# A change to a kernel

A Trainium2 kernel in Tile for eight cores. Each change is traced through the code before it is run; then its result is given, and at the end why.

## The inputs

From the reference program:

~~~python
kernel_name = 'mk_seq_preln_d2_jaxref_r4_8cdb87'
~~~

The reference program's inputs, by name, type and shape, before any split over the cores:

~~~text
L0_attn_hidden_states: bfloat16 [4, 512, 512]
L0_attn_Wi: bfloat16 [512, 512]
L0_attn_Wf: bfloat16 [512, 512]
L0_attn_Wg: bfloat16 [512, 512]
L0_attn_g_norm_weight: bfloat16 [512]
L0_attn_Wo: bfloat16 [512, 512]
L0_ffn_w_gate: bfloat16 [2048, 512]
L0_ffn_w_up: bfloat16 [2048, 512]
L0_ffn_w_down: bfloat16 [512, 2048]
L1_attn_Wqkv: bfloat16 [512, 3072]
L1_attn_Wo: bfloat16 [2048, 512]
L1_ffn_W: bfloat16 [512, 512]
L1_ffn_b: bfloat16 [512]
L1_ffn_lora_A: bfloat16 [8, 16, 512]
L1_ffn_lora_B: bfloat16 [8, 512, 16]
L1_ffn_gate_w: bfloat16 [8, 512]
L1_ffn_gate_b: bfloat16 [8]
~~~

## The kernel

This version passes the check below.

~~~python
from contextlib import ExitStack
import ml_dtypes
import numpy as np
import concourse.bass as bass
from concourse import mybir
from concourse.libnrt import PhysicalAddress, get_dma_mask_from_physical, logical_to_physical_core_id
BF = mybir.dt.bfloat16
F32 = mybir.dt.float32
U32 = mybir.dt.uint32
ACT = mybir.ActivationFunctionType
ALU = mybir.AluOpType
AX = mybir.AxisListType
NPBF = ml_dtypes.bfloat16
ALL8 = ("core_a", "core_b", "hbm")
def input_shard_spec():
    return {
        "L0_attn_hidden_states": (("core_a", "core_b"), None, None),
        "L0_attn_Wi": ("hbm", None),
        "L0_attn_Wf": ("hbm", None),
        "L0_attn_Wg": ("hbm", None),
        "L0_attn_g_norm_weight": ("hbm",),
        "L0_ffn_w_gate": (ALL8, None),
        "L0_ffn_w_up": (ALL8, None),
        "L0_ffn_w_down": (None, ALL8),
        "L1_attn_Wo": ("hbm", None),
        "L1_ffn_W": (ALL8, None),
        "L1_ffn_lora_A": (ALL8, None, None),
        "L1_ffn_gate_w": (ALL8, None),
        "L1_ffn_lora_B": (None, ALL8, None),
    }
def _rope_tables():
    half = 64
    fr = 1.0 / 10000.0 ** (np.arange(0, 128, 2, dtype=np.float32) / 128.0)
    ang = np.arange(512, dtype=np.float32)[:, None] * fr[None, :]
    cos, sin = np.cos(ang).T, np.sin(ang).T
    c = np.concatenate([cos, cos], 0)
    s = np.concatenate([sin, -sin], 0)
    sc = 128.0 ** -0.5
    t = np.stack([c * sc, s * sc, c, s, -s * sc, -s], 1)
    t = t.reshape(128, 6, 2, 1, 256)
    return np.ascontiguousarray(t.reshape(128, 6 * 512)).astype(NPBF)
def kernel(tc, ins, outs):
    nc = tc.nc
    out = outs[0]
    pid = nc.partition_id()
    par = pid % 2
    PSUM = bass.MemoryType.PSUM
    identc = nc.inline_tensor(np.eye(128, dtype=NPBF), name="identc")
    maskc = nc.inline_tensor((np.triu(np.ones((128, 128)), 1) * -2.3819763e38).astype(NPBF), name="maskc")
    ropec = nc.inline_tensor(_rope_tables(), name="ropec")
    iotac = nc.inline_tensor(np.tile(np.arange(8, dtype=np.float32), (128, 1)), name="iotac")
    with tc.tile_pool(name="sb", bufs=1) as sb, tc.tile_pool(name="wk", bufs=2) as wk, \
            tc.tile_pool(name="ps", bufs=1, space=PSUM) as ps, ExitStack() as manual:
        manual.enter_context(tc.manual_schedule(engines={mybir.EngineType.PE, mybir.EngineType.Activation,
                                                         mybir.EngineType.DVE, mybir.EngineType.Pool}))
        def T(name, shape, dt=BF, tag=None):
            return sb.tile(shape, dt, name=name, **({"tag": tag, "bufs": 1} if tag else {}))
        cnt = [0]
        def W(tag, shape, dt=BF, bufs=2):
            cnt[0] += 1
            return wk.tile(shape, dt, name=f"{tag}_{cnt[0]}", tag=tag, bufs=bufs)
        def P(tag, shape=(128, 512), dt=F32):
            cnt[0] += 1
            return ps.tile(list(shape), dt, name=f"p{tag}{cnt[0]}", tag=tag, bufs={"t": 2, "s": 4, "m": 2}[tag])
        def PB(tag="t"):
            return P(tag, (128, 8, 128), BF)
        vcopy, acopy = nc.vector.tensor_copy, nc.scalar.copy
        flat = lambda a: a.rearrange("p a b -> p (a b)")
        gA = T("gA", [128, 8, 1024])
        uA = T("uA", [128, 8, 1024])
        dA = T("dA", [128, 8, 1088])
        lA = T("lA", [128, 8, 324])
        rsq = T("rsq", [128, 4], F32)
        rh = [T(f"rh{eb}", [128, 256]) for eb in range(2)]
        xf = [T(f"xf{j}", [128, 2, 4, 128]) for j in range(2)]
        r1 = [T(f"r1_{j}", [128, 512]) for j in range(2)]
        fall = [T(f"fall{j}", [128, 8, 512]) for j in range(2)]
        shared = [gA[:], uA[:], dA[:], lA[:], rsq[:], rh[0][:], rh[1][:], xf[0][:], xf[1][:], r1[0][:], r1[1][:], fall[0][:], fall[1][:]]
        xt = T("xt", [128, 4, 512])
        xv = ins["L0_attn_hidden_states"][0].rearrange("(t p) d -> p t d", p=128)
        ident = T("ident", [128, 128])
        nc.sync.dma_start(out=xt[:, 0:2, :], in_=xv[:, 0:2, :])
        nc.scalar.dma_start(out=xt[:, 2:4, :], in_=xv[:, 2:4, :])
        nc.sync.dma_start(out=ident[:], in_=identc[:, :])
        gate_on = [None]
        def after(d):
            if gate_on[0] is not None:
                tc.add_manual_dep(d.ins, gate_on[0], mybir.DependencyInfo(mybir.DependencyClass.Sync, mybir.DependencyReason.DATA),
                                  reason="keeps the DMA engines free for the gather")
        def load(name, n, key, eng=None, tag=None):
            t = T(name, [128, n, ins[key].shape[1]], tag=tag)
            after((eng or nc.sync).dma_start(out=t[:], in_=ins[key].rearrange("(t p) d -> p t d", p=128)))
            return t
        wf = load("wf", 2, "L0_attn_Wf", tag="a0")
        wi = load("wi", 2, "L0_attn_Wi", tag="a1")
        wg = load("wg", 2, "L0_attn_Wg", tag="a2")
        fg = load("fg", 2, "L0_ffn_w_gate", tag="a3")
        other = 1 - par
        wov = ins["L0_attn_Wo"].rearrange("(t p) e -> p t e", p=128)
        wo = T("wo", [128, 4, 256], tag="ao0")
        nc.sync.dma_start(out=wo[:], in_=wov[:, :, bass.ds(par * 256, 256)])
        fu = load("fu", 2, "L0_ffn_w_up", tag="a4")
        wo2 = W("xb", [128, 4, 256])
        nc.sync.dma_start(out=wo2[:], in_=wov[:, :, bass.ds(other * 256, 256)])
        fd = load("fd", 4, "L0_ffn_w_down", tag="ao1")
        lb = T("lb", [64, 8, 16])
        nc.sync.dma_start(out=lb[:], in_=ins["L1_ffn_lora_B"].rearrange("e o r -> o e r"))
        pk = T("pk", [81, 512])
        nc.sync.dma_start(out=pk[0:64, :], in_=ins["L1_ffn_W"][:, :])
        nc.sync.dma_start(out=pk[64:80, :], in_=ins["L1_ffn_lora_A"][0])
        nc.sync.dma_start(out=pk[80:81, :], in_=ins["L1_ffn_gate_w"][:, :])
        gwb = T("gwb", [128, 2])
        nc.sync.dma_start(out=gwb[:], in_=ins["L0_attn_g_norm_weight"].rearrange("(b p) -> p b", p=128))
        warm = T("warm", [128, 512], tag="d0")
        act0 = T("act0", [128, 2])
        nc.vector.memset(warm[:], 0.0)
        nc.scalar.activation(act0[:, 0:1], warm[:, 0:1], ACT.Silu)
        nh = T("nh", [128, 4], F32)
        ones = T("ones", [128, 1])
        onesq = T("onesq", [128, 128])
        mn512 = T("mn512", [128, 128])
        nc.gpsimd.memset(nh[:], -0.5)
        nc.gpsimd.memset(ones[:], 1.0)
        nc.gpsimd.memset(onesq[:], 1.0)
        nc.gpsimd.memset(mn512[:], -1.0 / 512)
        idx = [T(f"idx{k}", [128, 2]) for k in range(2)]
        nc.scalar.copy(idx[0][:, bass.ds(par, 1)], warm[:, 0:1])
        nc.vector.tensor_copy(idx[1][:, bass.ds(par, 1)], warm[:, 0:1])
        wm = P("m")
        for k in range(8):
            nc.tensor.matmul(wm[:], warm[:, bass.ds(par * 128, 128)] if k == 3 else warm[:, 0:128], warm[:], start=True, stop=True)
        def TW(src, rows, cols, tag="s"):
            p = PB(tag)
            for c in range(cols):
                for r in range(rows):
                    nc.tensor.transpose(p[:, c * rows + r, :], src[:, r, c * 128:(c + 1) * 128], ident[:])
            return flat(p[:])
        lastx = [None]
        def TX(src, tag="t"):
            p = PB(tag)
            for d in range(4):
                lastx[0] = nc.tensor.transpose(p[:, d, :], src[:, d * 128:(d + 1) * 128], ident[:]).ins.name
            return p[:, 0:4, :]
        last_ve = [None]
        def rstd(mv, n):
            ve = W("ve", [128, n], F32)
            rs = W("rs", [128, n], F32)
            last_ve[0] = nc.vector.tensor_scalar(ve[:], mv[:, :, 1], 1e-5, None, ALU.add).ins.name
            nc.gpsimd.tensor_tensor(rs[:], ve[:], nh[:, 0:n], ALU.pow)
            return rs
        def bn(st, mv, t, src):
            nc.vector.bn_stats(st[:, t, :], src)
            nc.vector.bn_aggr(mv[:, t, :], st[:, t, :])
        def center(src, mv, rs, t):
            xn = W("xn", [128, 512], bufs=4)
            nc.vector.tensor_scalar(xn[:], src, mv[:, t, 0:1], rs[:, t:t + 1], ALU.subtract, ALU.mult)
            return xn
        with tc.collective(replica_groups=[list(range(8))], shared_outs=shared, sems=17) as cc:
            def send(fn):
                for arm in tc.SwitchCoreId([mybir.EngineType.Pool], n=128):
                    me = int(arm)
                    lg = arm.logical
                    r = lg % 8
                    pp = logical_to_physical_core_id(lg - r + (r ^ 1), arm.node_id_4, trn_type="TRN2")
                    pa = PhysicalAddress.from_phys(pp)
                    mask_ = get_dma_mask_from_physical(me, pp)
                    for s, dst, src in fn(r % 2):
                        cc.remote_dma(dst, src, remote_sem=cc.sems[s], pid=pa.pnc, routing_id=pa.rid, dma_engine_mask=mask_)
                return fn, bin(mask_).count("1")
            def wait(h, ns=None):
                fn, n = h
                for s, dst, src in fn(0):
                    cc.wait_inc(cc.sems[s], n, acquire=[dst], expected_ns=ns)
            def pair(fn, ns=None):
                wait(send(fn), ns)
            def gather(dst, src, s):
                inc = cc.remote_dma_broadcast_einops(dst[:], src[:], remote_sem=cc.sems[s], repeat="R p f -> S p R f")
                cc.wait_inc(cc.sems[s], inc, acquire=[dst[:]])
            xnT = T("xnT", [128, 4, 512], tag="b")
            w0T = T("w0T", [128, 4, 1024], tag="c")
            wfT, wiT, wgT = (w0T[:, k, :].rearrange("p (a b) -> p a b", a=4) for k in range(3))
            woT = w0T[:, 3, :].rearrange("p (a b) -> p a b", a=2)
            gmine = T("gmine", [128, 1024], tag="e0")
            umine = T("umine", [128, 1024], tag="ao2")
            dmine = T("dmine", [128, 1088], tag="ao3")
            st01, st23 = (W("st", [128, 2, 6], F32) for _ in range(2))
            mv01, mv23 = (W("mv", [128, 2, 2], F32) for _ in range(2))
            nc.vector.bn_stats(st01[:, 0, :], xt[:, 0, :])
            nc.vector.bn_stats(st01[:, 1, :], xt[:, 1, :])
            nc.vector.bn_stats(st23[:, 0, :], xt[:, 2, :])
            nc.vector.bn_aggr(mv01[:, 0, :], st01[:, 0, :])
            nc.vector.bn_aggr(mv01[:, 1, :], st01[:, 1, :])
            nc.vector.bn_stats(st23[:, 1, :], xt[:, 3, :])
            rs01 = rstd(mv01, 2)
            nc.vector.bn_aggr(mv23[:, 0, :], st23[:, 0, :])
            nc.vector.bn_aggr(mv23[:, 1, :], st23[:, 1, :])
            identf = T("identf", [128, 128], F32)
            rs23 = rstd(mv23, 2)
            p = TW(wf, 2, 4)
            acopy(w0T[:, 0, :], p)
            xn0 = center(xt[:, 0, :], mv01, rs01, 0)
            xn1 = center(xt[:, 1, :], mv01, rs01, 1)
            p = TW(wi, 2, 4)
            acopy(w0T[:, 1, :], p)
            p = TW(wg, 2, 4)
            acopy(w0T[:, 2, :], p)
            pa0 = TX(xn0)
            pa1 = TX(xn1)
            vcopy(xnT[:, :, 0:128], pa0)
            xn2 = center(xt[:, 2, :], mv23, rs23, 0)
            vcopy(xnT[:, :, 128:256], pa1)
            xn3 = center(xt[:, 3, :], mv23, rs23, 1)
            p = TW(fg, 2, 4)
            acopy(gmine[:], p)
            gather(gA, gmine, 0)
            pw = P("m")
            def wmean(m, src):
                for e in range(2):
                    for t in range(4):
                        nc.tensor.matmul(m[:, e:e + 1], src[:, t, e * 128:(e + 1) * 128], mn512[:, 0:1], start=t == 0, stop=t == 3)
            pwo = TW(wo, 4, 2)
            pa2 = TX(xn2)
            vcopy(xnT[:, :, 256:384], pa2)
            wmean(pw, wo)
            nwf = T("nwf", [128, 4], F32)
            nwb = T("nwb", [128, 4])
            acopy(nwf[:, 0:2], pw[:, 0:2])
            gw = T("gw", [128, 2], F32)
            nc.gpsimd.tensor_copy(gw[:], gwb[:])
            nc.gpsimd.tensor_copy(identf[:], ident[:])
            mown = T("mown", [128, 2], F32)
            acopy(mown[:, 0:1], mv01[:, bass.ds(par, 1), 0])
            acopy(mown[:, 1:2], mv23[:, bass.ds(par, 1), 0])
            def proj(wT, eb, tag, m=None, lo=0, hi=512):
                m = m or P(tag)
                for d in range(4):
                    nc.tensor.matmul(m[:, lo:hi], wT[:, d, eb * 128:(eb + 1) * 128], xnT[:, d, lo:hi], start=d == 0, stop=d == 3)
                return m
            hT = [T(f"hT{eb}", [128, 512]) for eb in range(2)]
            sq = T("sq", [128, 2, 512], tag="d0")
            so = T("so", [128, 2, 512], tag="d1")
            th, gate, si, nb, o2 = ([W(n, [128, 512], d) for _ in range(2)] for n, d in
                                    (("PTq", F32), ("pbs", F32), ("si", BF), ("PTs", F32), ("pb", F32)))
            def gates(eb, mf):
                nc.scalar.activation(th[eb][:], mf[:], ACT.Tanh, scale=0.5)
                nc.gpsimd.tensor_scalar(gate[eb][:], th[eb][:], 0.5, 0.5, ALU.mult, ALU.add)
            def scan(eb):
                nc.vector.scalar_tensor_tensor(nb[eb][:], th[eb][:], 1.0, si[eb][:], ALU.subtract, ALU.mult)
                nc.vector.tensor_tensor_scan(o2[eb][:], gate[eb][:], nb[eb][:], 0.0, ALU.mult, ALU.subtract)
            pa3 = TX(xn3)
            vcopy(xnT[:, :, 384:512], pa3)
            mf0 = proj(wfT, 0, "m", None, 0, 256)
            proj(wfT, 0, "m", mf0, 256, 512)
            for e in range(2):
                nc.vector.tensor_scalar(woT[:, e, :], pwo[:, e * 512:(e + 1) * 512], nwf[:, e:e + 1], None, ALU.add)
            xown = [xt[:, bass.ds(par + 2 * j, 1), :].squeeze(1) for j in range(2)]
            xc = [W("t1", [128, 512]) for _ in range(2)]
            for j in range(2):
                nc.vector.tensor_scalar(xc[j][:], xown[j], mown[:, j:j + 1], None, ALU.subtract)
            gates(0, mf0)
            mi0 = proj(wiT, 0, "m")
            nc.scalar.activation(si[0][:], mi0[:], ACT.Silu)
            mf1 = proj(wfT, 1, "m")
            gates(1, mf1)
            scan(0)
            mi1 = proj(wiT, 1, "m")
            nc.scalar.activation(si[1][:], mi1[:], ACT.Silu)
            nc.scalar.activation(so[:, 0, :], o2[0][:], ACT.Silu, scale=0.5)
            mg0 = proj(wgT, 0, "s")
            scan(1)
            nc.scalar.activation(sq[:, 0, :], mg0[:], ACT.Square)
            mg1 = proj(wgT, 1, "s")
            def hmul(eb, mg):
                for j in range(2):
                    c = slice(j * 256, j * 256 + 256)
                    n = lambda a: a.rearrange("p (q t) -> p q t", q=2)
                    nc.vector.scalar_tensor_tensor(hT[eb][:].rearrange("p (q t) -> p q t", q=2)[:, :, j * 128:(j + 1) * 128],
                                                   n(mg[:, c]), gw[:, eb:eb + 1], n(so[:, eb, c]), ALU.mult, ALU.mult)
            hmul(0, mg0)
            nc.scalar.activation(sq[:, 1, :], mg1[:], ACT.Square)
            nc.scalar.activation(so[:, 1, :], o2[1][:], ACT.Silu, scale=0.5)
            pfu = TW(fu, 2, 4, "t")
            msq = P("m")
            wmean(msq[:, 8:10], wo2)
            for t in range(4):
                for eb in range(2):
                    nc.tensor.matmul(msq[:, t:t + 1], sq[:, eb, t * 128:(t + 1) * 128], ones[:], start=eb == 0, stop=eb == 1)
            ssq = T("ssq", [128, 4], F32)
            acopy(ssq[:], msq[:, 0:4])
            hsq = send(lambda q: [(1, rsq[:], ssq[:])])
            hh = [send(lambda q: [(2, rh[0][:], hT[0][:, (1 - q) * 256:(2 - q) * 256])])]
            acopy(nwf[:, 2:4], msq[:, 8:10])
            pwo2 = TW(wo2, 4, 2, "t")
            woT2 = W("xa", [128, 2, 512])
            for e in range(2):
                nc.scalar.activation(woT2[:, e, :], pwo2[:, e * 512:(e + 1) * 512], ACT.Identity, bias=nwf[:, 2 + e:3 + e])
            po = [P("m") for _ in range(2)]
            def wo0(eb, j):
                nc.tensor.matmul(po[j][:], hT[eb][:, bass.ds(par * 256 + j * 128, 128)], woT[:, eb, :], start=eb == 0, stop=False)
            for j in range(2):
                wo0(0, j)
            hmul(1, mg1)
            hh.append(send(lambda q: [(3, rh[1][:], hT[1][:, (1 - q) * 256:(2 - q) * 256])]))
            vcopy(umine[:], pfu)
            for j in range(2):
                wo0(1, j)
            wait(hsq)
            tot = T("tot", [128, 2], F32)
            rms = T("rms", [128, 2], F32)
            own2 = lambda a: a[:].rearrange("p (j q) -> p j q", q=2)[:, :, bass.ds(par, 1)].squeeze(2)
            nc.vector.tensor_tensor(tot[:], own2(ssq), own2(rsq), ALU.add)
            nc.vector.tensor_scalar(tot[:], tot[:], 1.0 / 512, 1e-5, ALU.mult, ALU.add)
            nc.gpsimd.tensor_tensor(rms[:], tot[:], nh[:, 0:2], ALU.pow)
            wait(hh[0])
            wait(hh[1])
            for eb in range(2):
                for j in range(2):
                    nc.tensor.matmul(po[j][:], rh[eb][:, j * 128:(j + 1) * 128], woT2[:, eb, :], start=False, stop=eb == 1)
            pkT = PB("s")
            for d in range(4):
                nc.tensor.transpose(pkT[:, d, 0:81], pk[:, d * 128:(d + 1) * 128], ident[0:81, 0:81])
            nc.tensor.transpose(pkT[:, 4, 0:64], lb[:].rearrange("o e r -> o (e r)"), ident[0:64, 0:64])
            pkm = T("pkm", [128, 4, 81])
            acopy(pkm[:], pkT[:, 0:4, 0:81])
            nc.scalar.mul(nwb[:], nwf[:], -1.0)
            x1h = [W("t2", [128, 512]) for _ in range(2)]
            for j in range(2):
                nc.vector.scalar_tensor_tensor(x1h[j][:], po[j][:], rms[:, j:j + 1], xc[j][:], ALU.mult, ALU.add)
            gather(uA, umine, 12)
            x1T = T("x1T", [128, 4, 256], tag="e0")
            pfd = PB("s")
            def fdT(c):
                for t in range(4):
                    nc.tensor.transpose(pfd[:, c * 4 + t, :], fd[:, t, c * 128:(c + 1) * 128], ident[:])
            fdT(0)
            p = TX(x1h[0])
            acopy(x1T[:, :, 0:128], p)
            fdT(1)
            vcopy(dmine[:, 0:1024], flat(pfd[:]))
            vcopy(dmine[:, 1024:1088], pkT[:, 4, 0:64])
            gather(dA, dmine, 13)
            pmean = P("s")
            for j in range(2):
                for k in range(4):
                    src = hT[k][:, bass.ds(par * 256 + j * 128, 128)] if k < 2 else rh[k - 2][:, j * 128:(j + 1) * 128]
                    nc.tensor.matmul(pmean[:, 96 + j:97 + j], src, nwb[:, k:k + 1], start=k == 0, stop=k == 3)
            p = TX(x1h[1])
            acopy(x1T[:, :, 128:256], p)
            for d in range(4):
                nc.tensor.matmul(pmean[:, 0:81], mn512[:], pkm[:, d, :], start=d == 0, stop=d == 3)
            st1 = W("st", [128, 2, 6], F32)
            mv1 = W("mv1", [128, 2, 2], F32)
            rs1 = T("rs1", [128, 2], F32)
            ve1 = W("ve", [128, 2], F32)
            for j in range(2):
                nc.vector.bn_stats(st1[:, j, :], x1h[j][:])
            for j in range(2):
                nc.vector.bn_aggr(mv1[:, j, :], st1[:, j, :])
            pmine = T("pmine", [128, 324])
            nc.vector.tensor_scalar(ve1[:], mv1[:, :, 1], 1e-5, None, ALU.add)
            nc.gpsimd.tensor_tensor(rs1[:], ve1[:], nh[:, 0:2], ALU.pow)
            nc.vector.tensor_tensor(pmine[:].rearrange("p (a b) -> p a b", a=4), pkm[:],
                                    pmean[:, 0:81].unsqueeze(1).to_broadcast([128, 4, 81]), ALU.add)
            rpm = T("rpm", [128, 2], F32)
            nc.vector.tensor_tensor(rpm[:], pmean[:, 96:98], rms[:], ALU.mult)
            gather(lA, pmine, 14)
            gate_on[0] = cc.last_trigger.ins.name
            x1 = [T(f"x1b{j}", [128, 512], F32) for j in range(2)]
            iota = T("iota", [128, 8], F32)
            after(nc.sync.dma_start(out=iota[:], in_=iotac[:, :]))
            qkv = T("qkv", [128, 4, 1536])
            wq = ins["L1_attn_Wqkv"].rearrange("(t p) c -> p t c", p=128)
            after(nc.sync.dma_start(out=qkv[:, :, 1024:1280], in_=wq[:, :, bass.ds(par * 256 + 2048, 256)]))
            after(nc.sync.dma_start(out=qkv[:, :, 0:1024], in_=wq[:, :, bass.ds(par * 1024, 1024)]))
            after(nc.sync.dma_start(out=qkv[:, :, 1280:1536], in_=wq[:, :, bass.ds(par * 256 + 2560, 256)]))
            mask = T("mask", [128, 128])
            after(nc.sync.dma_start(out=mask[:], in_=maskc[:, :]))
            gbb = T("gbb", [128, 8])
            after(nc.sync.dma_start(out=gbb[:], in_=ins["L1_ffn_gate_b"][:].partition_broadcast(128)))
            bb = T("bb", [128, 512])
            after(nc.sync.dma_start(out=bb[:], in_=ins["L1_ffn_b"][:].partition_broadcast(128)))
            aT = T("aT", [128, 8, 2, 256], tag="c")
            def hidden(src, r, tag, m=None, lo=0, hi=256):
                m = m or P(tag, (128, 2, 256))
                for hb in range(2):
                    for d in range(4):
                        c = d * 256 + hb * 128
                        nc.tensor.matmul(m[:, hb, lo:hi], src[:, r, c:c + 128], x1T[:, d, lo:hi], start=d == 0, stop=d == 3)
                return m
            def gmul(r, m):
                g = W("PTq", [128, 2, 256], F32)
                nc.vector.tensor_tensor(g[:], m[:], rsb[:].unsqueeze(1).to_broadcast([128, 2, 256]), ALU.mult)
                nc.scalar.activation(aT[:, r, :, :], g[:], ACT.Silu)
            ms = [hidden(gA, r, "s", None, 0, 128) for r in range(3)]
            for j in range(2):
                nc.vector.scalar_tensor_tensor(x1[j][:], po[j][:], rms[:, j:j + 1], xown[j], ALU.mult, ALU.add)
            rsb = T("rsb", [128, 256], F32)
            for r in range(8):
                m = hidden(gA, r, "s", ms[r], 128, 256) if r < 3 else hidden(gA, r, "s")
                if r == 1:
                    prs = P("t", (128, 256))
                    for j in range(2):
                        nc.tensor.matmul(prs[:, j * 128:(j + 1) * 128], rs1[:, j:j + 1].to_broadcast([128, 128]), identf[:],
                                         start=True, stop=True)
                    acopy(rsb[:], prs[:])
                    gmul(0, ms[0])
                if r:
                    gmul(r, m)
            nc.scalar.activation(act0[:, 1:2], aT[:, 7, 0, 0:1], ACT.Exp)
            rope = gA[:, 0:6, 512:1024].rearrange("p k (j t) -> p k j t", j=2)
            after(nc.sync.dma_start(out=gA[:, 0:6, 512:1024], in_=ropec[:, :].rearrange("p (k c) -> p k c", k=6)))
            for r in range(8):
                m = hidden(uA, r, "s")
                nc.vector.tensor_tensor(aT[:, r, :, :], m[:], aT[:, r, :, :], ALU.mult)
            x2b = [T(f"x2b{j}", [128, 512], F32, tag=f"a{2+j}") for j in range(2)]
            for j in (1, 0):
                nc.scalar.activation(x2b[j][:], bb[:], ACT.Identity, bias=rpm[:, j:j + 1])
            x2 = [T(f"x2_{j}", [128, 512], F32, tag=f"a{j}") for j in range(2)]
            xo = [T(f"xo{j}", [128, 4, 128]) for j in range(2)]
            lA3 = lA[:].rearrange("p r (d k) -> p r d k", d=4)
            l1T = [lA3[:, :, d, 0:64] for d in range(4)]
            def down(j, lo, hi, m):
                for k in range(lo, hi):
                    r, hb = k // 2, k % 2
                    nc.tensor.matmul(m[:], aT[:, r, hb, j * 128:(j + 1) * 128], dA[:, r, hb * 512:(hb + 1) * 512],
                                     start=k == 0, stop=k == 15)
            def later(i, name):
                tc.add_manual_dep(i.ins, name, mybir.DependencyInfo(mybir.DependencyClass.NoSync, mybir.DependencyReason.SCHED_ONLY),
                                  reason="the longer chain comes first")
            def ln_a(src):
                st = W("st", [128, 1, 6], F32)
                mv = W("mv1", [128, 1, 2], F32)
                bn(st, mv, 0, src)
                rs = rstd(mv, 1)
                return mv, rs
            xoc = [None]
            def send_x(j, p, ns=None):
                xoc[0] = vcopy(xo[j][:], p).ins.name
                acopy(xf[j][:, bass.ds(par, 1), :, :].squeeze(1), p)
                pair(lambda q: [(4 + j, xf[j][:, q, :, :], xo[j][:])], ns)
            md1 = P("m")
            down(1, 0, 16, md1)
            nc.vector.scalar_tensor_tensor(x2[1][:], md1[:], rs1[:, 1:2], x1[1][:], ALU.mult, ALU.add)
            mva, rsa = ln_a(x2[1][:])
            md0 = P("m")
            down(0, 0, 11, md0)
            xa = center(x2[1][:], mva, rsa, 0)
            p = TX(xa)
            send_x(1, p)
            down(0, 11, 16, md0)
            nc.vector.scalar_tensor_tensor(x2[0][:], md0[:], rs1[:, 0:1], x1[0][:], ALU.mult, ALU.add)
            mvb, rsb = ln_a(x2[0][:])
            xb_ = center(x2[0][:], mvb, rsb, 0)
            manual.close()
            woA = uA[:, :, 0:512]
            nc.sync.dma_start(out=woA, in_=ins["L1_attn_Wo"].rearrange("(t p) d -> p t d", p=128))
            QT = gA[:, :, 0:512]
            ao = [[T(f"ao{j}{g}", [128, 4, 256], tag=f"ao{2 * j + g}") for g in range(2)] for j in range(2)]
            KT = T("KT", [128, 2, 512], tag="d0")
            V = T("V", [128, 4, 256], tag="d1")
            parts = [gA[:, 6 + j, 512:1024] for j in range(2)]
            lastk = [None, None, None]
            def qk(j, u, tag="m", dep=None):
                m = P(tag, (128, 2, 256))
                for h in range(2):
                    for d in range(4):
                        c = u * 256 + h * 128
                        i = nc.tensor.matmul(m[:, h, :], qkv[:, d, c:c + 128], xf[j][:, :, d, :], start=d == 0, stop=d == 3)
                        lastk[0] = i.ins.name
                        if dep:
                            later(i, dep)
                raw = W("raw", [128, 512], bufs=4)
                acopy(raw[:], flat(m[:]))
                return raw
            def rope_(j, u, raw, pool, swap):
                k = 2 if u == 4 else 0
                tok = slice(256 * j, 256 * j + 256)
                t1 = W("t1", [128, 512])
                t2 = W("t2", [128, 512])
                dst = KT[:, :, tok] if u == 4 else QT[:, 2 * u:2 * u + 2, tok]
                r3, a3, b3 = (z[:].rearrange("p (a b) -> p a b", a=2) for z in (raw, t1, t2))
                tb = lambda lo, hi, kk: rope[lo:hi, kk, j, :].unsqueeze(1).to_broadcast([hi - lo, 2, 256])
                i = (nc.gpsimd if pool else nc.vector).tensor_tensor(a3, r3, tb(0, 128, k), ALU.mult)
                first = j == 1 and u == 4
                if first:
                    later(i, last_ve[0])
                if swap:
                    sw = W("sw", [128, 512], bufs=3)
                    nc.sync.dma_start(out=sw[0:64, :], in_=raw[64:128, :])
                    nc.sync.dma_start(out=sw[64:128, :], in_=raw[0:64, :])
                    (nc.gpsimd if pool == 2 else nc.vector).tensor_tensor(b3, sw[:].rearrange("p (a b) -> p a b", a=2), tb(0, 128, 4 if u < 4 else 5), ALU.mult)
                else:
                    i = nc.vector.tensor_tensor(b3[0:64], r3[64:128], tb(64, 128, k + 1), ALU.mult)
                    later(i, last_ve[0] if first else xoc[0])
                    i = nc.vector.tensor_tensor(b3[64:128], r3[0:64], tb(0, 64, k + 1), ALU.mult)
                    later(i, xoc[0])
                i = nc.vector.tensor_tensor(dst, a3, b3, ALU.add)
                if u == 4 and j == 0:
                    lastk[1] = i.ins.name
                elif swap:
                    later(i, lastk[1])
            def vproj(j, tag="m", dep=None, cp=acopy):
                m = P(tag, (128, 2, 256))
                for q in range(2):
                    for d in range(4):
                        i = nc.tensor.matmul(m[:, q, :], xf[j][:, q, d, :], qkv[:, d, 1280:1536], start=d == 0, stop=d == 3)
                        if dep:
                            later(i, dep)
                cp(V[:, 2 * j:2 * j + 2, :], m[:])
            units = [(3, 0), (2, 0), (3, 1), (2, 1), (1, 0), (1, 1), (0, 0), (0, 1)]
            HPB = (4, 2, 1, 1)
            un = [None] * 8
            def scores(i):
                qt, g = units[i]
                K = (qt + 1) * 128
                n = HPB[qt]
                pb = W(("pbq", "pbs", "pb", "pb")[qt], [128, 4, (128, 256, 512, 512)[qt]], bufs=2)
                nm, su, rl = (W(t, [128, 4], F32, bufs=4) for t in ("nm", "su", "rl"))
                for h0 in range(0, 4, n):
                    m = P("s", (128, n, K))
                    for hh in range(n):
                        h = 4 * g + h0 + hh
                        nc.tensor.matmul(m[:, hh, :], QT[:, h, qt * 128:(qt + 1) * 128], KT[:, g, 0:K], start=True, stop=False)
                        k_ = nc.tensor.matmul(m[:, hh, qt * 128:K], ident[:], mask[:], start=False, stop=True)
                        if i == 0:
                            lastk[2] = k_.ins.name
                    j_ = nc.vector.tensor_reduce(nm[:, h0:h0 + n], m[:], AX.X, ALU.max, negate=True)
                    if i == 0 and h0 == 1:
                        lastk[1] = j_.ins.name
                    for hh in range(h0, h0 + n):
                        nc.scalar.activation(pb[:, hh, 0:K], m[:, hh - h0, :], ACT.Exp, bias=nm[:, hh:hh + 1],
                                             scale=1.0, accum_out=su[:, hh:hh + 1])
                    if n > 1 or h0 % 2:
                        lo = h0 if n > 1 else h0 - 1
                        nc.vector.reciprocal(rl[:, lo:h0 + n], su[:, lo:h0 + n])
                        for hh in range(lo, h0 + n):
                            nc.vector.tensor_scalar(pb[:, hh, 0:K], pb[:, hh, 0:K], rl[:, hh:hh + 1], None, ALU.mult)
                un[i] = [pb, None]
            def trans(i, both=False, tag="t"):
                qt, g = units[i]
                nk = qt + 1
                pb = un[i][0]
                PTs = W(("PTr", "PTq", "PTs", "PTs")[qt], [128, (1, 2, 4, 4)[qt], 4, 128], bufs=2)
                un[i][1] = PTs
                for k0 in range(0, nk, 2):
                    kn = min(2, nk - k0)
                    p = PB(tag)
                    for kk in range(kn):
                        for hh in range(4):
                            nc.tensor.transpose(p[:, kk * 4 + hh, :], pb[:, hh, (k0 + kk) * 128:(k0 + kk + 1) * 128], ident[:])
                    dst, src = PTs[:, k0:k0 + kn, :, :].rearrange("p a b c -> p (a b c)"), flat(p[:, 0:kn * 4, :])
                    if both:
                        cut = 512 if kn == 2 else 256
                        vcopy(dst[:, 0:cut], src[:, 0:cut])
                        acopy(dst[:, cut:], src[:, cut:])
                    else:
                        (acopy if k0 else vcopy)(dst, src)
            def values(i, tag="m"):
                qt, g = units[i]
                PTs = un[i][1]
                m = P(tag)
                for kt in range(qt + 1):
                    nc.tensor.matmul(m[:], V[:, kt, g * 128:(g + 1) * 128], flat(PTs[:, kt, :, :]), start=kt == 0, stop=kt == qt)
                acopy(ao[qt // 2][g][:, :, qt % 2 * 128:qt % 2 * 128 + 128], m[:].rearrange("p (a b) -> p a b", a=4))
            mw = [None, None]
            def wout(j, lo, hi, which=(0, 1)):
                if lo == 0 and which[0] == 0:
                    mw[:] = [P("s"), P("s")] if j == 0 else [P("m"), P("m")]
                for w in which:
                    off = (other, par)[w] * 128
                    for h in range(lo, hi):
                        nc.tensor.matmul(mw[w][:], ao[j][h // 4][:, h % 4, bass.ds(off, 128)], woA[:, h, :], start=h == 0, stop=h == 7 and not (w and j))
            def swap1(j):
                acopy(parts[j], mw[0][:])
                pair(lambda q: [(6 + j, r1[j][:], parts[j])], 1500)
            xs = [None, None]
            def x3_own(j):
                if j:
                    nc.tensor.matmul(mw[1][:], ident[:], r1[1][:], start=False, stop=True)
                    xs[1] = mw[1][:], mw[1][:]
                    return
                xsh = W("xsh", [128, 512])
                nc.vector.tensor_tensor(xsh[:], mw[1][:], x2[j][:], ALU.add)
                xs[j] = xsh, mw[1]
            def lora(j, last):
                xsh, xsb = xs[j]
                x3 = W("x3", [128, 512])
                add1, add2 = x2[j], x2b[j]
                if last:
                    add1, add2 = r1[j], W("xa", [128, 512], F32)
                    nc.gpsimd.tensor_tensor(add2[:], x2b[j][:], r1[j][:], ALU.add)
                for lo in (0, 256):
                    nc.vector.tensor_tensor(x3[:, lo:lo + 256], xsh[:, lo:lo + 256], add1[:, lo:lo + 256], ALU.add)
                p = TX(x3, "t" if last else "s")
                xT = W("x3T", [128, 4, 128])
                acopy(xT[:], p)
                if last:
                    junk(4, lastx[0])
                mv, rs = ln_a(x3[:])
                yield
                ml = P("m")
                mg_ = P("s", (128, 8))
                for d in range(4):
                    nc.tensor.matmul(mg_[:], xT[:, d, :], lA3[:, :, d, 80], start=d == 0, stop=d == 3)
                for d in range(4):
                    nc.tensor.matmul(ml[:, 0:128], xT[:, d, :], lA3[:, :, d, 64:80], start=d == 0, stop=d == 3)
                if last:
                    lgx = ml
                    ms_ = [P("m", (128, 256)), P("s", (128, 256))]
                    for k in range(2):
                        for d in range(4):
                            nc.tensor.matmul(ms_[k][:], xT[:, d, :], l1T[d][:, 4 * k:4 * k + 4, :], start=d == 0, stop=False)
                else:
                    lgx = W("lgx", [128, 128], F32)
                    acopy(lgx[:], ml[:, 0:128])
                lg = W("lg", [128, 8], F32)
                nc.vector.scalar_tensor_tensor(lg[:], mg_[:], rs[:], gbb[:], ALU.mult, ALU.add)
                yield
                m8 = W("m8", [128, 8], F32)
                i8 = W("i8", [128, 8], U32)
                nc.vector.max(m8[:], lg[:])
                eg = W("tg", [128, 1], F32)
                nc.scalar.activation(eg[:], m8[:, 0:1], ACT.Exp, scale=-1.0, bias=m8[:, 1:2])
                nc.vector.max_index(i8[:], m8[:], lg[:])
                wa = W("wa", [128, 2, 8], F32)
                nc.vector.tensor_tensor(wa[:], iota[:].unsqueeze(1).to_broadcast([128, 2, 8]),
                                        i8[:, 0:2].unsqueeze(2).to_broadcast([128, 2, 8]), ALU.is_equal)
                yield
                sg = W("dv", [128, 1], F32)
                nc.vector.tensor_scalar(sg[:], eg[:], 1.0, None, ALU.add)
                ww = W("ww", [128, 8], F32)
                nc.vector.scalar_tensor_tensor(ww[:], wa[:, 1, :], eg[:], wa[:, 0, :], ALU.mult, ALU.add)
                rg = W("rg", [128, 1], F32)
                nc.vector.reciprocal(rg[:], sg[:])
                gx = W("gx", [128, 128])
                gi = nc.vector.scalar_tensor_tensor(gx[:].rearrange("p (e r) -> p e r", e=8), lgx[:, 0:128].rearrange("p (e r) -> p e r", e=8),
                                               rg[:], ww[:].unsqueeze(2).to_broadcast([128, 8, 16]), ALU.mult, ALU.mult)
                xb = W("xb", [128, 512], F32)
                xi = nc.vector.tensor_tensor(xb[:], xsb[:], add2[:], ALU.add)
                if last:
                    later(xi, gi.ins.name)
                yield
                p = PB()
                nc.tensor.transpose(p[:, 0, :], gx[:], ident[:])
                gxT = W("gxT", [128, 128])
                (acopy if last else vcopy)(gxT[:], p[:, 0, :])
                yield
                if last:
                    for k in range(2):
                        nc.tensor.matmul(ms_[k][:], gxT[:], dA[:, 4 * k:4 * k + 4, 1024:1088], start=False, stop=True)
                else:
                    mo = P("m")
                    for d in range(4):
                        nc.tensor.matmul(mo[:], xT[:, d, :], l1T[d], start=d == 0, stop=False)
                    nc.tensor.matmul(mo[:], gxT[:], dA[:, :, 1024:1088], start=False, stop=True)
                for lo, hi in ((0, 256), (256, 512)) if last else ((0, 512),):
                    fi = nc.vector.scalar_tensor_tensor(fall[j][:, 0, lo:hi], ms_[lo // 256][:] if last else mo[:], rs[:], xb[:, lo:hi], ALU.mult, ALU.add)
                    if not last:
                        later(fi, last_ve[0])
                yield
                if last:
                    send_out(j, ((0, 256, ((8, 4), (16, 8))), (256, 512, ((9, 8),))))
                else:
                    send_out(j, ((0, 512, ((10, 2), (11, 4), (15, 8))),))
                yield
            def send_out(j, parts_):
                for arm in tc.SwitchCoreId([mybir.EngineType.Pool, mybir.EngineType.SP], n=128):
                    me = int(arm)
                    lg = arm.logical
                    r = lg % 8
                    for lo, hi, ss in parts_:
                        if r:
                            pp = logical_to_physical_core_id(lg - r, arm.node_id_4, trn_type="TRN2")
                            pa = PhysicalAddress.from_phys(pp)
                            mask_ = get_dma_mask_from_physical(me, pp)
                            cc.remote_dma(fall[j][:, r, lo:hi], fall[j][:, 0, lo:hi], remote_sem=cc.sems[next(sm for sm, q in ss if r < q)],
                                          pid=pa.pnc, routing_id=pa.rid, dma_engine_mask=mask_)
                            continue
                        def arrive(sm, q0, q1):
                            cnt_ = sum(bin(get_dma_mask_from_physical(logical_to_physical_core_id(lg + q, arm.node_id_4, trn_type="TRN2"), me)).count("1")
                                       for q in range(q0, q1))
                            cc.wait_inc(cc.sems[sm], cnt_, acquire=[fall[j][:, q0:q1, lo:hi]])
                        def store(b0, b1, q0, q1):
                            dst = out[b0:b1, 256 * j + 128 * q0:256 * j + 128 * q1, lo:hi].rearrange("b (q p) d -> p b q d", p=128)
                            src = fall[j][:, 2 * b0:2 * b1, lo:hi].rearrange("p (b q) d -> p b q d", q=2)[:, :, q0:q1, :]
                            if b1 - b0 == 1:
                                dst, src = dst[:, 0, :, :], src[:, 0, :, :]
                            else:
                                dst, src = dst[:, :, 0, :], src[:, :, 0, :]
                            nc.sync.dma_start(out=dst, in_=src)
                        if j:
                            store(0, 1, 0, 1)
                        q0 = 1
                        for sm, q1 in ss:
                            arrive(sm, q0, q1)
                            if q1 - q0 == 7:
                                store(0, 4, 0, 1)
                                store(0, 4, 1, 2)
                            else:
                                if q0 == 1:
                                    store(0, 1, j, 2)
                                for b in range((q0 + 1) // 2, q1 // 2):
                                    for q in ((0, 1), (1, 2)) if j and b == 1 else ((0, 2),):
                                        store(b, b + 1, *q)
                            q0 = q1
            p = TX(xb_)
            send_x(0, p, 1500)
            def qr(j, u, tag, pool, swap):
                raw = qk(j, u, tag)
                rope_(j, u, raw, pool, swap)
            qr(1, 4, "m", False, False)
            qr(1, 0, "s", True, False)
            qr(1, 1, "m", True, False)
            raw2 = qk(1, 2, "m")
            qr(0, 4, "m", False, False)
            raw3 = qk(1, 3, "s", lastk[0])
            vproj(1, "s", lastk[0])
            scores(0)
            vproj(0, "m", lastk[2])
            scores(1)
            rope_(1, 2, raw2, 2, True)
            rope_(1, 3, raw3, 2, True)
            trans(0)
            values(0)
            qr(0, 0, "m", 2, True)
            scores(2)
            trans(1)
            values(1)
            qr(0, 1, "m", 2, True)
            qr(0, 2, "m", 2, True)
            scores(3)
            trans(2)
            values(2)
            qr(0, 3, "m", 2, True)
            for j in (1, 0):
                nc.gpsimd.tensor_tensor(x2b[j][:], x2[j][:], x2b[j][:], ALU.add)
            trans(3)
            scores(4)
            scores(6)
            values(3)
            scores(5)
            scores(7)
            wout(1, 0, 8, (0,))
            swap1(1)
            trans(4)
            trans(6)
            wout(1, 0, 8, (1,))
            values(4)
            trans(5, True)
            values(6, "s")
            trans(7, True, "s")
            values(5, "s")
            x3_own(1)
            l = lora(1, False)
            next(l)
            values(7)
            wout(0, 0, 4)
            next(l)
            wout(0, 4, 8, (0,))
            swap1(0)
            next(l)
            next(l)
            wout(0, 4, 8, (1,))
            next(l)
            jk = P("t")
            def junk(n, dep=None):
                for _ in range(n):
                    i = nc.tensor.matmul(jk[:], onesq[:], hT[0][:], start=True, stop=True)
                    later(i, dep)
            x3_own(0)
            l0 = lora(0, True)
            next(l0)
            next(l)
            next(l)
            for _ in l0:
                pass
~~~

## The check

Each version is built for the chip and then run in the instruction-level simulator with its race detector on. The run must end, and the outputs must be finite and agree with the reference within bounds. A version can fail by a data race, a semaphore race, a deadlock, NaN or inf, wrong values, a read of memory that it has not written, or a refusal by the build. The simulator fills memory that was never written with NaN and refuses most reads of bytes that still belong to an earlier tile. Tile gives a tile its slot at its first write; tiles of one tag take their slots in the order in which the code first writes them, while other ready work may be reordered; a deadlock over slots is found when the kernel is built.

## Change 1, to the kernel above

~~~diff
--- before.py
+++ after.py
@@ -516,6 +516,7 @@
                 n = HPB[qt]
                 pb = W(("pbq", "pbs", "pb", "pb")[qt], [128, 4, (128, 256, 512, 512)[qt]], bufs=2)
                 nm, su, rl = (W(t, [128, 4], F32, bufs=4) for t in ("nm", "su", "rl"))
+                dg = W("dg", [128, 4, 128]) if i < 4 else None
                 for h0 in range(0, 4, n):
                     m = P("s", (128, n, K))
                     for hh in range(n):
@@ -533,9 +534,14 @@
                     if n > 1 or h0 % 2:
                         lo = h0 if n > 1 else h0 - 1
                         nc.vector.reciprocal(rl[:, lo:h0 + n], su[:, lo:h0 + n])
+                        if dg is not None:
+                            w = h0 + n - lo
+                            nc.gpsimd.tensor_tensor(dg[:, lo:h0 + n, :], ident[:].unsqueeze(1).to_broadcast([128, w, 128]),
+                                                    rl[:, lo:h0 + n].unsqueeze(2).to_broadcast([128, w, 128]), ALU.mult)
+                            continue
                         for hh in range(lo, h0 + n):
                             nc.vector.tensor_scalar(pb[:, hh, 0:K], pb[:, hh, 0:K], rl[:, hh:hh + 1], None, ALU.mult)
-                un[i] = [pb, None]
+                un[i] = [pb, None, dg]
             def trans(i, both=False, tag="t"):
                 qt, g = units[i]
                 nk = qt + 1
@@ -547,7 +553,11 @@
                     p = PB(tag)
                     for kk in range(kn):
                         for hh in range(4):
-                            nc.tensor.transpose(p[:, kk * 4 + hh, :], pb[:, hh, (k0 + kk) * 128:(k0 + kk + 1) * 128], ident[:])
+                            src = pb[:, hh, (k0 + kk) * 128:(k0 + kk + 1) * 128]
+                            if un[i][2] is None:
+                                nc.tensor.transpose(p[:, kk * 4 + hh, :], src, ident[:])
+                            else:
+                                nc.tensor.matmul(p[:, kk * 4 + hh, :], src, un[i][2][:, hh, :], start=True, stop=True)
                     dst, src = PTs[:, k0:k0 + kn, :, :].rearrange("p a b c -> p (a b c)"), flat(p[:, 0:kn * 4, :])
                     if both:
                         cut = 512 if kn == 2 else 256
~~~

### Trace

1. The diff by hunk.
 - Hunk 1: a new wk tag `dg`, `[128, 4, 128]` bf16, default two slots, for units `i < 4`.
 - Hunk 2: for those units the DVE scaling of `pb` is skipped. A Pool `tensor_tensor` builds `dg` from `ident` and `rl`. `un[i]` gains a third entry.
 - Hunk 3: in `trans`, units with `dg` use `nc.tensor.matmul(p[...], src, dg[:, hh, :], start=True, stop=True)` in place of `nc.tensor.transpose(..., ident[:])`. The output is still the `PB(tag)` tile.

2. Does the algebra of hunks 2 and 3 hold? `dg[p, hh, q] = ident[p, q] * rl[p, hh]`, a diagonal matrix. A matmul gives `src.T @ dg`, so element `[k, q]` is `pb[q, k] * rl[q]`: the normalised, transposed probability. Unnormalised `pb` is at most 1, because the bias is the negated row maximum. The values are right up to rounding of `rl` to bf16.

3. Do the loops of `scores` fill all of `dg`? Units 0 to 3 are (3,0), (2,0), (3,1), (2,1), so `n = HPB[qt] = 1`.
 - At `h0 = 0` the condition `n > 1 or h0 % 2` is false.
 - At `h0 = 1`, `lo = 0`, `w = 2`, and heads 0 and 1 are written.
 - At `h0 = 2` nothing is written; at `h0 = 3`, `lo = 2` and heads 2 and 3 are written.
 All four heads are filled before `trans` reads them, and `rl[:, lo:h0 + n]` comes from the reciprocal on the line before. The `continue` skips only the scaling loop. For units 4 to 7 `dg` is None and both old paths remain.

4. Is the Pool instruction legal? Its operands `ident`, `rl` and `dg` are SBUF tiles, so Pool's lack of a PSUM port is not touched. Shapes agree at `[128, 2, 128]`. The cross-engine dependencies (DVE `rl` to Pool, Pool `dg` to PE) run through tracked tiles.

5. Can the two `dg` slots deadlock? The code order is scores(0), scores(1), trans(0), scores(2), trans(1), scores(3), trans(2), trans(3). Unit 2 takes the slot of unit 0, whose readers in trans(0) stand earlier on PE; unit 3 takes that of unit 1 after trans(1). On Pool, `dg` of units 0 and 1 precedes the `rope_(1, 2, raw2, 2, True)` work, and nothing it needs stands behind it. No cycle.

6. Does the new matmul have a legal output? `PB` is `return P(tag, (128, 8, 128), BF)`, so `p[:, kk * 4 + hh, :]` is a bf16 PSUM slice. The Trainium skill's PSUM page states that TensorE writes fp32 on trn2, except for transposes, which write the input dtype uncast; bf16 matmul output belongs to another chip.

7. Does anything already in the kernel use such a matmul? `PB` tiles are written at `TW`, `TX`, `pkT`, `pfd`, the `gx` transpose in `lora` and `trans`, all by `nc.tensor.transpose`. The matmul targets `wm`, `pw`, `m`, `msq`, `mw`, `po`, `md1`, `md0`, `pmean`, `prs`, `ml`, `mg_`, `ms_`, `mo` and `jk` come from `P(...)` with default F32. So the new line is the first ordinary matmul into bf16 PSUM. Its `start=True, stop=True` does not make it a transpose. This is an operand that the hardware rules do not allow, on units 0 to 3, found when the instruction is built. The builder's own check line is not printed.

8. Does `dg` fit? It takes 4 * 128 * 2 = 1024 bytes a slot, 2048 in all. Sum of pool `sb`, each tile padded to 32 bytes:
 - shared: 16384 + 16384 + 17408 + 5184 + 32 + 1024 + 4096 + 2048 + 16384 = 78944;
 - `xt` 4096, `ident` 256, `a0`–`a4` 10240, `ao0`–`ao3` 2048 * 3 + 2176 = 8320: 101856;
 - `lb` 256, `pk` 1024, `gwb` 32, `d0`/`d1` 4096, `act0`/`nh`/`ones` 96, `onesq`/`mn512` 512, `idx` 64: 107936;
 - `b` 4096, `c` 8192, `e0` 2048, `identf` 512, four small tiles 128, `hT` 2048, three small 96: 125056;
 - `pkm`/`pmine` 1344, `rs1`/`rpm` 64, `x1b` 4096, `iota` 32, `qkv` 12288, `mask` 256, `gbb` 32, `bb` 1024, `rsb` 1024, `xo` 2048: 147264.

9. Pool `wk`:
 - `xb` 4096, `ve`/`rs` 128, `xn` 4096, `st` 128, `mv`/`mv1` 128: 8576;
 - `PTq` 4096, `pbs` 4096, `si` 2048, `PTs` 8192, `pb` 8192, `t1`/`t2` 4096, `xa` 4096: 43392;
 - `raw` 4096, `sw` 3072, `pbq` 2048, `nm`/`su`/`rl` 384, `PTr` 2048, `xsh` 2048, `x3` 2048, `x3T` 2048, `lgx` 1024: 62208;
 - eight small `lora` tags 576, `gx`/`gxT` 1024: 63808.
 The total before is 211072 bytes. With 224 KiB less 16 KiB, the Trainium skill's SBUF page gives about 208 KiB: about 1,800 bytes free. After `dg` the sum is 213120, slightly over. The margin is thinner than the word "about" in that limit, so this is a second suspicion pointing at the build, not a certainty alone.

10. Do `first_mm` clears spoil neighbours in the bank? Each of the eight slices in `p` is one complete matmul; bits are cleared, not data, and nothing accumulates. No fault there.

11. Weighing. The arithmetic, order and slots close. The bf16 PSUM output of an ordinary matmul breaks a stated rule on every schedule, and the space sum overshoots slightly; both are met at build time, before any run. The forecast is a refusal by the build. The remaining chance of a pass rests on the builder letting the bf16 output through and the space just fitting.

Verdict before the run: the build refuses it (chance of passing: 14 in 100).

### Result

The version was refused by the build.

~~~text
AssertionError: matmul output must be fp32 out.dtype=bfloat16
~~~

## Trying a fix

Steps 6 and 7 found this: `out.dtype=bfloat16` is the `PB(tag)` slice given to `nc.tensor.matmul` for units 0 to 3. Those units need F32 tiles, four slices per bank. Step 9's overshoot is mended by placing `dg` in the equal-sized `pbq` slots.

~~~diff
--- before.py
+++ after.py
@@ -517,5 +517,5 @@
                 pb = W(("pbq", "pbs", "pb", "pb")[qt], [128, 4, (128, 256, 512, 512)[qt]], bufs=2)
                 nm, su, rl = (W(t, [128, 4], F32, bufs=4) for t in ("nm", "su", "rl"))
-                dg = W("dg", [128, 4, 128]) if i < 4 else None
+                dg = W("pbq", [128, 4, 128]) if i < 4 else None
                 for h0 in range(0, 4, n):
                     m = P("s", (128, n, K))
@@ -549,7 +549,8 @@
                 PTs = W(("PTr", "PTq", "PTs", "PTs")[qt], [128, (1, 2, 4, 4)[qt], 4, 128], bufs=2)
                 un[i][1] = PTs
-                for k0 in range(0, nk, 2):
-                    kn = min(2, nk - k0)
-                    p = PB(tag)
+                step = 2 if un[i][2] is None else 1
+                for k0 in range(0, nk, step):
+                    kn = min(step, nk - k0)
+                    p = PB(tag) if un[i][2] is None else P(tag, (128, 4, 128))
                     for kk in range(kn):
                         for hh in range(4):
@@ -565,5 +566,5 @@
                         acopy(dst[:, cut:], src[:, cut:])
                     else:
-                        (acopy if k0 else vcopy)(dst, src)
+                        (acopy if k0 > 1 else vcopy)(dst, src)
             def values(i, tag="m"):
                 qt, g = units[i]
~~~

Each F32 tile holds 4 * 128 * 4 = 2048 bytes, one bank, so the eight PSUM slots still suffice. The copies cast to bf16 and cover every key tile. SBUF returns to 211072 bytes by step 9's count. `pbq` passes through units 0, 1, 2, 3, 6 and 7, and each predecessor's `trans` stands earlier, so no slot cycle appears. Rounding of `rl` to bf16 and the new Pool order remain small risks. Chance of passing: 85 in 100.

The patched version passed the check.

The pass confirms that F32 tiles remove the refusal and that `dg` works in the `pbq` slots; the patched version was not run on a chip. The patch cures the fault and keeps the diagonal matmul. It gives up copy batching, 14 PSUM tiles for units 0 to 3 instead of 8, and makes the `pbq` tiles of units 6 and 7 wait for `dg` slots. No run tried the F32 tiles with the separate `dg` tag, so the overshoot remains unproven.

## Why change 1 failed

The rule comes from the message, and the Trainium skill's PSUM page agrees: on trn2 an ordinary matmul writes fp32, and only a transpose writes its input dtype uncast. That exception protected these lines before the change, when `nc.tensor.transpose` with `ident[:]` wrote the same bf16 tile. Multiplying by a diagonal matrix is an ordinary matmul, whatever its `start` and `stop`.

On a chip. The build refuses this version, so no program exists and nothing reaches a chip.

The trace in hindsight. Step 6 decided the case and step 7 supported it; both hold. Step 7 noted that the builder's check line is not printed; the message settles that doubt.

The sums of steps 8 and 9 recount to 147264 + 63808 = 211072 bytes, and 213120 with a separate `dg` tag. The suspected overrun stays open: the message does not concern space, and the skill page gives its limit only as "about" 208 KiB. The patched version adds no such tag, so its pass does not tell whether the separate one would have fitted. That pass does bear out the algebra of step 2 within the check's bounds.

To carry over. When a PE transpose is replaced by a matmul, for instance to fold a diagonal scale into it, check the dtype of the PSUM tile it writes: on trn2 a transpose may write bf16 there, while an ordinary matmul must write fp32.
